# A change to a kernel

A Trainium2 kernel in Tile for eight cores. Each change is traced through the code before it is run; then its result is given, and at the end why.

## The inputs

From the reference program:

~~~python
kernel_name = 'mk_flamingo_gated_d1_seqx_r4_d4dccf'
~~~

The reference program's inputs, by name, type and shape, before any split over the cores:

~~~text
x: bfloat16 [4, 512, 512]
ctx_2048: bfloat16 [4, 1601, 512]
g_xattn: bfloat16 [1]
g_ffn: bfloat16 [1]
L0_ffn_w_gate: bfloat16 [512, 2048]
L0_ffn_w_up: bfloat16 [512, 2048]
L0_ffn_w_down: bfloat16 [2048, 512]
~~~

## The kernel

This version passes the check below.

~~~python
from contextlib import ExitStack
import numpy as np
import ml_dtypes
from concourse import bass, mybir
BF = mybir.dt.bfloat16
F32 = mybir.dt.float32
U16 = mybir.dt.uint16
ALU = mybir.AluOpType
ACT = mybir.ActivationFunctionType
ENG = mybir.EngineType
PSUM = bass.MemoryType.PSUM
SCALE = 1.0 / float(np.sqrt(32.0))
NKC = 13
def input_shard_spec():
    return {
        "x": (("core_a", "core_b"), None, None),
        "ctx_2048": (("core_a", "core_b"), None, None),
    }
def mask_table():
    p = np.arange(128)[:, None]
    pos = np.arange(128)
    loc = (3 - pos // 32) * 32 + pos % 32
    tabs = []
    for par in range(2):
        vis = lambda t: (p <= 2 * t[None, :] + par + 1).astype(np.float32)
        m = [np.tile(vis((loc + 32)[96:]), (1, 4)), np.tile(vis((loc - 32)[:96]), (1, 4)), np.tile(vis((loc - 96)[:32]), (1, 4))]
        tabs.append(np.concatenate(m, 1))
    return np.stack(tabs).astype(ml_dtypes.bfloat16)
def kernel(tc, ins, outs):
    nc = tc.nc
    x, ctx = ins["x"], ins["ctx_2048"]
    wg, wu, wd = ins["L0_ffn_w_gate"], ins["L0_ffn_w_up"], ins["L0_ffn_w_down"]
    out = outs[0]
    pid = nc.partition_id()
    par = nc.snap(pid % 2)
    table = nc.inline_tensor(mask_table(), name="masks")
    eye = nc.inline_tensor(np.eye(128, dtype=np.float32).astype(ml_dtypes.bfloat16), name="eye")
    with ExitStack() as es:
        one = es.enter_context(tc.tile_pool(name="one", bufs=1))
        ppool = es.enter_context(tc.tile_pool(name="pp", bufs=2))
        work = es.enter_context(tc.tile_pool(name="work", bufs=2))
        ps2 = es.enter_context(tc.tile_pool(name="ps2", bufs=2, space=PSUM))
        ps1 = es.enter_context(tc.tile_pool(name="ps1", bufs=1, space=PSUM))
        es.enter_context(tc.manual_schedule(engines={ENG.PE, ENG.Activation, ENG.DVE, ENG.SP}))
        xin = one.tile([128, 2, 2, 512], BF, name="xin")
        xv = x.rearrange("o (b a r two) d -> a r (o b) two d", b=2, a=4, two=2)
        C = one.tile([128, NKC, 512], BF, name="C")
        cv = ctx.rearrange("o s d -> (o s) d")
        ident = one.tile([128, 128], BF, name="ident")
        def load_x(eng, b, a):
            eng.dma_start(out=xin[32 * a:32 * a + 32, b], in_=xv[3 - a][:, b])
        def load_c(eng, a, b):
            eng.dma_start(out=C[:, a:b, :], in_=cv[a * 128:b * 128, :].rearrange("(k p) d -> p k d", p=128))
        load_x(nc.sync, 0, 0)
        load_x(nc.scalar, 0, 1)
        load_x(nc.sync, 0, 2)
        load_x(nc.scalar, 0, 3)
        load_c(nc.sync, 0, 2)
        nc.scalar.dma_start(out=ident[:], in_=eye[:])
        load_c(nc.sync, 2, 4)
        load_c(nc.scalar, 4, 6)
        cst = one.tile([128, 640], BF, name="cst")
        mh = one.tile([128, 1], F32, name="mh")
        nc.gpsimd.memset(mh[:], -0.5)
        zero = one.tile([128, 512], BF, name="zero")
        nc.vector.memset(zero[:], 0.0)
        warm2 = one.tile([128, 2], F32, name="warm2")
        nc.scalar.activation(warm2[:], zero[:, 0:2], ACT.Tanh)
        load_c(nc.sync, 6, 8)
        load_c(nc.sync, 8, 10)
        load_c(nc.sync, 10, 12)
        nc.gpsimd.memset(C[64:128, 12, :], 0.0)
        nc.sync.dma_start(out=C[:65, 12, :], in_=cv[1536:1601, :])
        for a in range(4):
            load_x(nc.sync, 1, a)
        nc.gpsimd.dma_start(out=cst[:], in_=table[:][bass.ds(par, 1)].rearrange("o p f -> (o p) f"))
        gx = one.tile([128, 2], BF, name="gx")
        nc.sync.dma_start(out=gx[:, 0:1], in_=ins["g_xattn"][:].partition_broadcast(128))
        nc.sync.dma_start(out=gx[:, 1:2], in_=ins["g_ffn"][:].partition_broadcast(128))
        Wg = one.tile([128, 4, 2048], BF, name="Wg")
        Wu = one.tile([128, 4, 2048], BF, name="Wu")
        Wd = one.tile([128, 4, 4, 512], BF, name="Wd")
        wgv = wg.rearrange("(k p) i -> p k i", p=128)
        wuv = wu.rearrange("(k p) i -> p k i", p=128)
        wdv = wd.rearrange("(s p c) d -> p s c d", p=128, c=4)
        for s in range(2):
            nc.sync.dma_start(out=Wg[:, 2 * s:2 * s + 2, :], in_=wgv[:, 2 * s:2 * s + 2, :])
            nc.sync.dma_start(out=Wu[:, 2 * s:2 * s + 2, :], in_=wuv[:, 2 * s:2 * s + 2, :])
        for s in range(2):
            nc.sync.dma_start(out=Wd[:, 2 * s:2 * s + 2], in_=wdv[:, 2 * s:2 * s + 2])
        V1 = one.tile([128, NKC, 16, 33], BF, name="V1")
        KT = one.tile([128, 4, NKC * 128], BF, name="KT")
        QT = one.tile([128, 4, 2, 4, 128], BF, name="QT")
        nc.vector.memset(QT[:], 0.0)
        nc.gpsimd.memset(V1[:, 0:12, :, 32:33], 1.0)
        nc.gpsimd.memset(V1[:, 12, :, 32:33], 0.0)
        nc.gpsimd.memset(V1[0:65, 12, :, 32:33], 1.0)
        P12 = [one.tile([128, 4, 128], BF, name=f"P12_{i}") for i in range(2)]
        tg = one.tile([128, 2], F32, name="tg")
        def v1_copy(k0, k1):
            nc.gpsimd.tensor_copy(V1[:, k0:k1, :, 0:32], C[:, k0:k1, :].rearrange("p k (h d) -> p k h d", d=32))
        def rsqrt(v, name):
            ve = work.tile([128, 1], F32, name=name + "e")
            nc.vector.tensor_scalar(out=ve[:], in0=v, scalar1=1e-5, scalar2=None, op0=ALU.add)
            r = work.tile([128, 1], F32, name=name + "r")
            rsqrt.last = nc.gpsimd.tensor_tensor(out=r[:], in0=ve[:], in1=mh[:], op=ALU.pow)
            return r
        def ln1(b):
            st = work.tile([128, 6], F32, name="st")
            mv = work.tile([128, 2], F32, name="mv")
            nc.vector.bn_stats(st[:], xin[:, b, bass.ds(par, 1), :].rearrange("p o d -> p (o d)"))
            nc.vector.bn_aggr(mv[:], st[:])
            r = rsqrt(mv[:, 1:2], f"ln1{b}")
            xn = work.tile([128, 512], BF, name="xn")
            nc.vector.tensor_scalar(out=xn[:], in0=xin[:, b, bass.ds(par, 1), :].rearrange("p o d -> p (o d)"), scalar1=mv[:, 0:1], scalar2=r[:, 0:1],
                                    op0=ALU.subtract, op1=ALU.mult)
            return xn
        def q_transposes(xn):
            tp = ps2.tile([128, 4, 128], BF, name="tp", tag="AV")
            for k in range(4):
                nc.tensor.transpose(tp[:, k, :], xn[:, k * 128:(k + 1) * 128], ident[:])
            return tp
        def k_transposes(i):
            n = min(2, NKC - 2 * i)
            T = ps1.tile([128, 2, 4, 128], BF, name="T", tag="GU"[i % 2])
            for kk in range(n):
                for hc in range(4):
                    nc.tensor.transpose(T[:, kk, hc, :], C[:, 2 * i + kk, hc * 128:(hc + 1) * 128], ident[:])
            return T
        def k_evac(i, T, lo, hi, eng):
            n = min(2, NKC - 2 * i)
            src = T[:, 0:n, lo:hi].rearrange("p k c f -> p c k f")
            dst = KT[:, lo:hi, 2 * i * 128:(2 * i + n) * 128].rearrange("p c (k f) -> p c k f", k=n)
            if eng is nc.scalar:
                nc.scalar.copy(dst, src)
            else:
                eng.tensor_copy(dst, src)
        x1 = [one.tile([128, 512], F32, name=f"x1_{b}") for b in range(2)]
        st2 = [one.tile([128, 4, 6], F32, name=f"st2_{b}") for b in range(2)]
        rc = one.tile([128, 2, 16, 1], F32, name="rc")
        steps = [(b, hc, g) for b in range(2) for hc in range(4) for g in range((10 + 2 * b) // 2)]
        Ptile, AVtile = {}, {}
        def step_scores(t):
            b, hc, g = steps[t]
            last = 8 + 2 * b
            if g == 0:
                Ptile[b, hc] = ppool.tile([128, 12, 512], BF, name="P")
            P = Ptile[b, hc]
            S = ps2.tile([128, 2, 512], F32, name="S", tag="S")
            for h in range(2):
                k = 2 * g + h
                if k <= last:
                    nc.tensor.matmul(S[:, h, :], KT[:, hc, k * 128:(k + 1) * 128], QT[:, hc, b].rearrange("p j q -> p (j q)"),
                                     start=True, stop=True)
                else:
                    nc.tensor.matmul(S[:, h, 0:384], KT[:, hc, k * 128:(k + 1) * 128], QT[:, hc, b, :, 0:96],
                                     start=True, stop=True, skip_group_check=True)
                    nc.tensor.matmul(S[:, h, 384:512], KT[:, hc, (k + 1) * 128:(k + 2) * 128], QT[:, hc, b, :, 0:32],
                                     start=True, stop=True, skip_group_check=True)
            nc.scalar.activation(P[:, 2 * g:2 * g + 2, :], S[:], ACT.Exp, scale=SCALE)
            if 2 * g == last:
                pa = P[:, last].rearrange("p (h q) -> p h q", h=4)[:, :, 96:128]
                nc.vector.tensor_tensor(out=pa, in0=pa, in1=cst[:, 0:128].rearrange("p (h q) -> p h q", h=4), op=ALU.mult)
                pb = P[:, last + 1, 0:384]
                nc.vector.tensor_tensor(out=pb, in0=pb, in1=cst[:, 128:512], op=ALU.mult)
                z = P12[hc % 2]
                nc.vector.tensor_tensor(out=z[:, :, 0:32], in0=P[:, last + 1, 384:512].rearrange("p (h q) -> p h q", h=4),
                                        in1=cst[:, 512:640].rearrange("p (h q) -> p h q", h=4), op=ALU.mult)
        def step_values(t):
            b, hc, g = steps[t]
            last = 8 + 2 * b
            if g == 0:
                AVtile[b, hc] = ps2.tile([128, 4, 33], F32, name="AV")
            AV, P, z = AVtile[b, hc], Ptile[b, hc], P12[hc % 2]
            for k in (2 * g, 2 * g + 1) if 2 * g < last else (last, last + 1, last + 2):
                for hh in range(4):
                    n = 128
                    if k <= last:
                        lhs = P[:, k, hh * 128:(hh + 1) * 128]
                    elif k == last + 1:
                        lhs, n = P[:, k, hh * 96:(hh + 1) * 96], 96
                    else:
                        lhs = z[:, hh, :]
                    nc.tensor.matmul(AV[0:n, hh, :], lhs, V1[:, k, hc * 4 + hh, :], start=(k == 0 and hh == 0),
                                     stop=(k == last + 2), skip_group_check=True)
            if 2 * g == last:
                r = rc[:, b, hc * 4:hc * 4 + 4]
                nc.vector.reciprocal(r, AV[:, :, 32:33])
                o1 = work.tile([128, 4, 32], F32, name="o1")
                nc.vector.tensor_tensor(out=o1[:], in0=AV[:, :, 0:32], in1=r.to_broadcast([128, 4, 32]), op=ALU.mult)
                sl = slice(hc * 128, (hc + 1) * 128)
                nc.vector.scalar_tensor_tensor(out=x1[b][:, sl], in0=o1[:].rearrange("p h d -> p (h d)"), scalar=tg[:, 0:1],
                                               in1=xin[:, b, bass.ds(par, 1), sl].rearrange("p o d -> p (o d)"), op0=ALU.mult, op1=ALU.add)
                nc.vector.bn_stats(st2[b][:, hc, :], x1[b][:, sl])
        hT, hs = {}, {}
        def ffn_in(b):
            m2 = work.tile([128, 2], F32, name="m2")
            nc.vector.bn_aggr(m2[:], st2[b][:])
            r2 = rsqrt(m2[:, 1:2], "ln2")
            h2 = work.tile([128, 512], BF, name="h2")
            nc.vector.tensor_scalar(out=h2[:], in0=x1[b][:], scalar1=m2[:, 0:1], scalar2=r2[:, 0:1],
                                    op0=ALU.subtract, op1=ALU.mult)
            return h2
        def ffn_transpose(b, h2):
            tp = ps1.tile([128, 4, 128], BF, name="tp2", tag="G")
            for k in range(4):
                nc.tensor.transpose(tp[:, k, :], h2[:, k * 128:(k + 1) * 128], ident[:])
            hT[b] = work.tile([128, 4, 128], BF, name="hT")
            nc.vector.tensor_copy(hT[b][:], tp[:])
            hs[b] = work.tile([128, 4, 4, 128], BF, name="hs")
        def gate_up(b, s, wide, post):
            if wide:
                GU = ps2.tile([128, 2, 4, 128], F32, name="GU", tag="S")
                G, U = GU[:, 0], GU[:, 1]
            else:
                G = ps1.tile([128, 4, 128], F32, name="G", tag="G")[:]
                U = ps1.tile([128, 4, 128], F32, name="U", tag="U")[:]
            h = work.tile([128, 4, 128], BF, name="h")
            a = work.tile([128, 4, 128], BF, name="a")
            a1 = work.tile([128, 4, 128], F32, name="a1")
            th = work.tile([128, 4, 128], BF, name="th")
            M = work.tile([128, 2, 128], BF, name="M")
            m = work.tile([128, 2, 128], BF, name="m")
            t1 = work.tile([128, 2, 128], BF, name="t1")
            th2 = work.tile([128, 1, 128], BF, name="th2")
            ge = work.tile([128, 4, 128], BF, name="ge")
            silu = b == 1
            def p0():
                if silu:
                    nc.scalar.activation(a1[:], G, ACT.Silu)
                else:
                    nc.scalar.activation(th[:], G, ACT.Tanh, scale=0.5)
            def p1():
                if not silu:
                    nc.vector.scalar_tensor_tensor(out=a1[:], in0=th[:], scalar=1.0, in1=G, op0=ALU.add, op1=ALU.mult)
            def p2():
                nc.vector.tensor_tensor(out=h[:], in0=a1[:], in1=U, op=ALU.mult)
                if silu:
                    nc.scalar.activation(a[:], h[:], ACT.Abs)
                else:
                    nc.vector.tensor_scalar(out=a[:].bitcast(U16), in0=h[:].bitcast(U16), scalar1=0x7FFF, scalar2=None, op0=ALU.bitwise_and)
            def p3():
                nc.vector.tensor_tensor(out=M[:], in0=a[:, 0:2, :], in1=a[:, 2:4, :], op=ALU.max)
                nc.vector.tensor_tensor(out=m[:], in0=a[:, 0:2, :], in1=a[:, 2:4, :], op=ALU.min)
                nc.vector.tensor_tensor(out=t1[:, 0, :], in0=M[:, 0, :], in1=M[:, 1, :], op=ALU.min)
                nc.vector.tensor_tensor(out=t1[:, 1, :], in0=m[:, 0, :], in1=m[:, 1, :], op=ALU.max)
                nc.vector.tensor_tensor(out=th2[:, 0, :], in0=t1[:, 0, :], in1=t1[:, 1, :], op=ALU.max)
            def p4():
                nc.vector.tensor_tensor(out=ge[:], in0=a[:], in1=th2[:].to_broadcast([128, 4, 128]), op=ALU.is_ge)
                nc.vector.tensor_tensor(out=hs[b][:, s], in0=ge[:], in1=h[:], op=ALU.mult)
            for ps, W in ((G, Wg), (U, Wu)):
                for c in range(4):
                    for k in range(4):
                        nc.tensor.matmul(ps[:, c, :], W[:, k, 512 * s + c:512 * s + 512:4], hT[b][:, k, :],
                                         start=(k == 0), stop=(k == 3), skip_group_check=True)
                    if c == 3:
                        if W is Wg:
                            post("g", p0, p1)
                        else:
                            post("u", p2, p3, p4)
                    yield
        def down(b, Y, s, lo, hi):
            for c in range(4):
                nc.tensor.matmul(Y[:, lo:hi], hs[b][:, s, c, :], Wd[:, s, c, lo:hi], start=(s == 0 and c == 0), stop=(s == 3 and c == 3))
        def send(res, n, name):
            every = one.tile([128, 8, n], BF, name="every" + name)
            with tc.collective(replica_groups=[list(range(8))], shared_outs=[every[:]], sems=1) as cc:
                inc = cc.remote_dma_broadcast_einops(every[:], res, remote_sem=cc.sems[0], repeat="R p f -> S p R f")
                cc.wait_inc(cc.sems[0], inc, acquire=[every[:]])
            return every
        def store(b, every, lo, hi):
            ov = out.rearrange("b (g a r two) d -> g a r b two d", g=2, a=4, two=2)
            for a in range(4):
                src = every[32 * a:32 * a + 32, :, 0:hi - lo].rearrange("p (b t) d -> p b t d", t=2)
                if hi - lo == 512:
                    nc.sync.dma_start(out=ov[b, 3 - a].rearrange("r b t d -> r b (t d)"), in_=src.rearrange("p b t d -> p b (t d)"))
                else:
                    for t, eng in enumerate((nc.sync, nc.scalar)):
                        eng.dma_start(out=ov[b, 3 - a][:, :, t, lo:hi], in_=src[:, :, t, :])
        wp = ps1.tile([128, 4, 128], F32, name="wp", tag="U")
        for i in range(12):
            nc.tensor.matmul(wp[:].rearrange("p a b -> p (a b)"), zero[:, 0:128], zero[:], start=True, stop=True)
        xn0 = ln1(0)
        ins0 = rsqrt.last.ins
        T = k_transposes(0)
        k_evac(0, T, 0, 1, nc.scalar)
        tp = q_transposes(xn0)
        for j in range(4):
            r = slice(32 * j, 32 * j + 32)
            nc.vector.tensor_copy(QT[r, 0, 0, j, :], tp[r, 0])
        step_scores(0)
        T1 = k_transposes(1)
        k_evac(1, T1, 0, 1, nc.vector)
        step_scores(1)
        k_evac(1, T1, 1, 4, nc.vector)
        k_evac(0, T, 1, 4, nc.vector)
        with tc.issue_after(ins0):
            for i in range(7):
                v1_copy(2 * i, min(2 * i + 2, NKC))
                if i == 3:
                    for q in P12:
                        nc.gpsimd.memset(q[:], 0.0)
        T2 = k_transposes(2)
        k_evac(2, T2, 0, 4, nc.vector)
        for j in range(4):
            r = slice(32 * j, 32 * j + 32)
            nc.vector.tensor_copy(QT[r, 1:4, 0, j, :], tp[r, 1:4])
        n = len(steps)
        late = None
        filler = iter(())
        h2 = {}
        agenda = {}
        now = [0]
        def post(kind, *fs):
            t = now[0]
            if kind == "g":
                agenda.setdefault(t + 1, []).append(fs[0])
                agenda.setdefault(t + 2, []).append(fs[1])
            else:
                for i, f in enumerate(fs):
                    agenda.setdefault(t + 2 + i, []).append(f)
        credit = 0.0
        for t in range(n):
            now[0] = t
            for f in agenda.pop(t, []):
                f()
            if t + 3 <= 6:
                Tn = k_transposes(t + 3)
                k_evac(t + 3, Tn, 0, 4, nc.vector)
            if t + 2 < n:
                step_scores(t + 2)
            if late is not None:
                step_values(late)
                late = None
            b, hc, g = steps[t]
            if 2 * g == 8 + 2 * b:
                late = t
            else:
                step_values(t)
            if t == 3:
                nc.scalar.activation(tg[:], gx[:], ACT.Tanh)
                nc.vector.tensor_scalar(out=tg[:, 1:2], in0=tg[:, 1:2], scalar1=0.5, scalar2=None, op0=ALU.mult)
            if t == 5:
                xn1 = ln1(1)
            if t == 7:
                tp = q_transposes(xn1)
                for j in range(4):
                    r = slice(32 * j, 32 * j + 32)
                    nc.vector.tensor_copy(QT[r, :, 1, j, :], tp[r])
            if t == 21:
                h2[0] = ffn_in(0)
            if t == 23:
                ffn_transpose(0, h2[0])
                def fill0():
                    for s in range(4):
                        yield from gate_up(0, s, False, post)
                filler = fill0()
            if t >= 24:
                credit += 1.35
                while credit >= 1:
                    next(filler, None)
                    credit -= 1
        now[0] = n
        step_values(late)
        for f in agenda.pop(n, []):
            f()
        for _ in filler:
            pass
        h2[1] = ffn_in(1)
        for t in sorted(agenda):
            for f in agenda[t]:
                f()
        Y0 = ps2.tile([128, 512], F32, name="Y0", tag="AV")
        for s in range(3):
            down(0, Y0, s, 0, 512)
        ffn_transpose(1, h2[1])
        down(0, Y0, 3, 0, 512)
        res0 = one.tile([128, 512], BF, name="res0")
        nc.vector.scalar_tensor_tensor(out=res0[:], in0=Y0[:], scalar=tg[:, 1:2], in1=x1[0][:], op0=ALU.mult, op1=ALU.add)
        ev0 = send(res0[:], 512, "0")
        store(0, ev0, 0, 512)
        nc.vector.tensor_scalar(out=tg[:, 1:2], in0=tg[:, 1:2], scalar1=2.0, scalar2=None, op0=ALU.mult)
        held = []
        def post1(kind, *fs):
            fs[0]()
            if kind == "u":
                for f in held:
                    f()
                held[:] = [fs[2]]
                fs[1]()
        for s in range(4):
            for _ in gate_up(1, s, True, post1):
                pass
        held[0]()
        Y1 = [ps2.tile([128, 512], F32, name=f"Y1{i}", tag="AV") for i in range(2)]
        for q in range(4):
            for i in range(2):
                down(1, Y1[i], q, 256 * i, 256 * i + 256)
        res1 = one.tile([128, 2, 256], BF, name="res1")
        for i in range(2):
            sl = slice(256 * i, 256 * i + 256)
            nc.vector.scalar_tensor_tensor(out=res1[:, i], in0=Y1[i][:, sl], scalar=tg[:, 1:2], in1=x1[1][:, sl], op0=ALU.mult, op1=ALU.add)
            ev = send(res1[:, i], 256, f"1{i}")
            store(1, ev, 256 * i, 256 * i + 256)
~~~

## The check

Each version is built for the chip and then run in the instruction-level simulator with its race detector on. The run must end, and the outputs must be finite and agree with the reference within bounds. A version can fail by a data race, a semaphore race, a deadlock, NaN or inf, wrong values, a read of memory that it has not written, or a refusal by the build. The simulator fills memory that was never written with NaN and refuses most reads of bytes that still belong to an earlier tile. Tile gives a tile its slot at its first write; tiles of one tag take their slots in the order in which the code first writes them, while other ready work may be reordered; a deadlock over slots is found when the kernel is built.

## Change 1, to the kernel above

~~~diff
--- before.py
+++ after.py
@@ -277,34 +277,31 @@
                 else:
                     for t, eng in enumerate((nc.sync, nc.scalar)):
                         eng.dma_start(out=ov[b, 3 - a][:, :, t, lo:hi], in_=src[:, :, t, :])
-        wp = ps1.tile([128, 4, 128], F32, name="wp", tag="U")
-        for i in range(12):
-            nc.tensor.matmul(wp[:].rearrange("p a b -> p (a b)"), zero[:, 0:128], zero[:], start=True, stop=True)
+        wp = ps2.tile([128, 512], F32, name="wp", tag="S")
+        for i in range(10):
+            nc.tensor.matmul(wp[:], zero[:, 0:128], zero[:], start=True, stop=True)
         xn0 = ln1(0)
         ins0 = rsqrt.last.ins
-        T = k_transposes(0)
-        k_evac(0, T, 0, 1, nc.scalar)
+        T = [k_transposes(0), k_transposes(1)]
+        k_evac(0, T[0], 0, 1, nc.scalar)
+        k_evac(0, T[0], 1, 4, nc.scalar)
+        k_evac(1, T[1], 0, 1, nc.vector)
+        k_evac(1, T[1], 1, 4, nc.scalar)
         tp = q_transposes(xn0)
         for j in range(4):
             r = slice(32 * j, 32 * j + 32)
             nc.vector.tensor_copy(QT[r, 0, 0, j, :], tp[r, 0])
+        T2 = k_transposes(2)
         step_scores(0)
-        T1 = k_transposes(1)
-        k_evac(1, T1, 0, 1, nc.vector)
         step_scores(1)
-        k_evac(1, T1, 1, 4, nc.vector)
-        k_evac(0, T, 1, 4, nc.vector)
+        k_evac(2, T2, 0, 1, nc.vector)
+        k_evac(2, T2, 1, 4, nc.vector)
         with tc.issue_after(ins0):
             for i in range(7):
                 v1_copy(2 * i, min(2 * i + 2, NKC))
                 if i == 3:
                     for q in P12:
                         nc.gpsimd.memset(q[:], 0.0)
-        T2 = k_transposes(2)
-        k_evac(2, T2, 0, 4, nc.vector)
-        for j in range(4):
-            r = slice(32 * j, 32 * j + 32)
-            nc.vector.tensor_copy(QT[r, 1:4, 0, j, :], tp[r, 1:4])
         n = len(steps)
         late = None
         filler = iter(())
@@ -324,11 +321,18 @@
             now[0] = t
             for f in agenda.pop(t, []):
                 f()
+            if t + 2 < n and t != 2:
+                step_scores(t + 2)
             if t + 3 <= 6:
                 Tn = k_transposes(t + 3)
-                k_evac(t + 3, Tn, 0, 4, nc.vector)
-            if t + 2 < n:
-                step_scores(t + 2)
+                k_evac(t + 3, Tn, 0, 1, nc.vector)
+                if t == 2:
+                    step_scores(t + 2)
+                k_evac(t + 3, Tn, 1, 4, nc.vector)
+            if t == 0:
+                for j in range(4):
+                    r = slice(32 * j, 32 * j + 32)
+                    nc.vector.tensor_copy(QT[r, 1:4, 0, j, :], tp[r, 1:4])
             if late is not None:
                 step_values(late)
                 late = None
@@ -340,9 +344,9 @@
             if t == 3:
                 nc.scalar.activation(tg[:], gx[:], ACT.Tanh)
                 nc.vector.tensor_scalar(out=tg[:, 1:2], in0=tg[:, 1:2], scalar1=0.5, scalar2=None, op0=ALU.mult)
-            if t == 5:
+            if t == 6:
                 xn1 = ln1(1)
-            if t == 7:
+            if t == 10:
                 tp = q_transposes(xn1)
                 for j in range(4):
                     r = slice(32 * j, 32 * j + 32)
~~~

### Trace

1. The diff, hunk by hunk.
 - Warm-up: `wp` moves from `ps1` tag "U" to `ps2` tag "S", shape [128, 512] F32 (one bank), 10 matmuls instead of 12.
 - Prologue: both `k_transposes(0)` and `k_transposes(1)` run first. Three evacuations go to `nc.scalar` and one to `nc.vector`. T2's transposes precede `step_scores(0)`, and its evacuation is split on DVE after `step_scores(1)`. The late QT copy for 1:4 is removed here.
 - Loop: `step_scores(t + 2)` moves ahead of `k_transposes(t + 3)` except at t = 2, the evacuation is split 0:1 and 1:4, and the QT 1:4 copy lands at t = 0.
 - `ln1(1)` moves from t = 5 to t = 6, and `q_transposes(xn1)` from t = 7 to t = 10.

2. PSUM space. Tag "AV" holds two tiles of one bank, tag "S" two of [128, 2, 512] F32 = 4096 B = two banks, "G" and "U" one bank each: 2 + 4 + 1 + 1 = 8 banks. `wp` is 2048 B inside a 4096 B slot, since a tag is sized to its largest tile. The total stays at 8. Each warm-up matmul writes 512 fp32, exactly one bank, the most the Trainium skill's PSUM page allows one output. `zero` is written by `nc.vector.memset(zero[:], 0.0)` before.

3. Order on tag "S": wp, S(0), S(1), S(2). S(1) needs wp's slot. Nobody reads wp, so its release depends only on its own matmuls, which precede on PE. S(2), in trip t = 0, needs S(0) back, which takes exp(0) on ACT. Behind its DMA issues, ACT's queue ahead of exp(0) is the Tanh, then `k_evac(0, T[0], 0, 1, nc.scalar)`, `k_evac(0, T[0], 1, 4, nc.scalar)` and `k_evac(1, T[1], 1, 4, nc.scalar)`. All three wait only on transposes issued earlier on PE. No cycle.

4. Could T1's two readers collide? `k_evac(1, T[1], 0, 1, nc.vector)` and `k_evac(1, T[1], 1, 4, nc.scalar)` read one bank from two engines, which the Trainium skill's PSUM page says raises a collision even for two reads. Tile, however, serializes any same-bank pair of two engines within a tensor, so the ACT copy waits for the DVE copy. That DVE copy stands behind ln1(0), which waits for Pool's `pow`. Pool's `pow` needs only `ve` and `mh`. The ACT copy is therefore delayed, not stuck. T0 is read by ACT alone.

5. Is the wider ACT copy legal? Source T[:, 0:2, 1:4] rearranged is [128, 3, 2, 128] bf16 in PSUM; destination is KT in SBUF with the same dims, three free dims. ScalarE may read any dtype from PSUM at its element size, and it writes SBUF here. Legal.

6. Tags "G" and "U": T0 G, T1 U, T2 G, T3 U, T4 G, T5 U, T6 G. T2's transposes on PE wait for both ACT copies of T0, which do not depend on T2. T3 at t = 0 waits for T1's DVE and ACT copies, both issued before the loop. T4 at t = 1 waits for `k_evac(2, ...)` on DVE, issued before the loop. T5 at t = 2 waits for T3's split copies from t = 0, and T6 at t = 3 for T4's from t = 1. Each wait points back in program order.

7. Are KT columns written before they are read? Steps 0 to 4 are b = 0, hc = 0, g = 0..4, and step u reads blocks 2u and 2u+1.
 - step_scores(0) reads blocks 0, 1 from T0; step_scores(1) blocks 2, 3 from T1. Both hc = 0 evacuations precede in the code.
 - t = 0: step_scores(2) reads blocks 4, 5, written by `k_evac(2, T2, 0, 1, nc.vector)` before the loop.
 - t = 1: step_scores(3) reads blocks 6, 7 from T3, evacuated at t = 0.
 - t = 2: step_scores(4) has last = 8. Block 8 comes from T4 (t = 1). For k = 9 the else arm reads block 9 and `KT[:, hc, (k + 1) * 128:(k + 2) * 128]`, block 10, which belongs to T5. An early call would read unwritten KT here. The guard `t != 2` skips it, and the inner `if t == 2` runs it after `k_evac(t + 3, Tn, 0, 1, nc.vector)` with t + 3 = 5. That copy writes blocks 10 and 11 for hc = 0. Written in time.
 - t = 3: step_scores(5) is hc = 1, g = 0, reading blocks 0, 1 of hc 1, which `k_evac(0, T[0], 1, 4, nc.scalar)` wrote.
 - Step 9 (called at t = 7) reads hc 1, block 10, evacuated at the end of t = 2. In b = 1 the last group reads block 12 from T6, t = 3.

8. Is step_scores called exactly once per step? The first call covers t = 0, 1, 3, ..., n − 3; the inner one covers t = 2, since 2 + 3 <= 6. With n = 44 the prologue supplies 0 and 1 and the loop 2 to 43. Complete.

9. QT. `QT[r, 0, 0, j, :]` is written before step_scores(0). `QT[r, 1:4, 0, j, :]` is written at t = 0, and its first reader is step_scores(5) at t = 3. QT for b = 1 is written at t = 10; its first reader is step 20, called at t = 18. The unwritten quadrants come from `nc.vector.memset(QT[:], 0.0)`.

10. Tag "AV", two slots. First writes: tp (prologue), AV(0,0) at t = 0, AV(0,1) at t = 5, AV(0,2) at t = 10, the second tp at t = 10, AV(0,3) at t = 15. AV(0,1) needs tp released; its last readers are DVE's copies at t = 0. AV(0,2) needs AV(0,0), read out when `late` 4 runs at t = 5. The second tp takes the slot of AV(0,1). Is that one free at t = 10? `step_values(late)` with late = 9 runs earlier in the same trip, and its DVE readers are issued before tp's copies. PE waits there for DVE, and DVE waits only on matmuls already issued. AV(0,3) at t = 15 finds `late` 14 already executed. Had tp been placed before that `late`, three tiles would compete; it is not.

11. DVE at t = 2: the hc 0 copy of T5, then the masks waiting on exp(4), then the 1:4 copy. exp(4) waits on PE's scores, which follow T5's transposes and the hc 0 copy. PE's next work, values(2), needs V1 and P of step 2, not the 1:4 copy. The mask writing `P12[0]` needs Pool's memset after `v1_copy` 3. Those copies need only C, whose loads are issued long before. No loop closes.

12. `ppool` holds two P tiles. P(0,2) is first written at t = 8 by step 10, after P(0,0)'s last read by `late` 4 at t = 5. P(0,3) at t = 13 follows `late` 9 at t = 10.

13. `ln1(1)` at t = 6 and its use at t = 10: `xn` has two slots and only two users, so xn1 survives the gap. `rsqrt.last` was saved as `ins0` before, so `issue_after(ins0)` is unaffected. The removed names `T1` and the old single `T` have no remaining user.

14. Weighing: no fault was found. The riskiest new access is step_scores(4)'s read of KT block 10, closed by the `t == 2` branch after `k_evac(t + 3, Tn, 0, 1, nc.vector)`. Next is the shared read of T1's bank, ordered by Tile. A pass is forecast; the small remaining doubt lies in the mixed-size tag "S" and the T1 bank.

Verdict before the run: it passes the check (chance of passing: 90 in 100).

### Result

The version passed the check.

## Why change 1 passed

A near version read memory that it had not written, or went out of bounds:

~~~text
concourse.bass_interp.WorkerFailure: Worker process crashed during simulation: 1 (exit code 1), 2 (exit code 1), 3 (exit code 1), 4 (exit code 1), 5 (exit code 1), 6 (exit code 1), 7 (exit code 1), 8 (exit code 1)
Worker 1 raised RuntimeError: Attempt to read data for sbuf tensor KT_175 (id: 18) accessed memory that's uninitialized
(The other workers' errors are in this exception's `raised`, and on stderr.)
~~~

From that version to this one:

~~~diff
--- before.py
+++ after.py
@@ -322,9 +322,11 @@
             for f in agenda.pop(t, []):
                 f()
-            if t + 2 < n:
+            if t + 2 < n and t != 2:
                 step_scores(t + 2)
             if t + 3 <= 6:
                 Tn = k_transposes(t + 3)
                 k_evac(t + 3, Tn, 0, 1, nc.vector)
+                if t == 2:
+                    step_scores(t + 2)
                 k_evac(t + 3, Tn, 1, 4, nc.vector)
             if t == 0:
~~~

The weakest place is `step_scores(4)`, the last group of b = 0, hc = 0 (g = 4, `last` = 8). Its else arm reads two blocks. One is block 9; the other is `KT[:, hc, (k + 1) * 128:(k + 2) * 128]`, which is block 10. Block 10 belongs to `k_transposes(5)`, which the loop runs only at t = 2, the very trip that issues these scores.

The old loop ran `k_transposes` and `k_evac` before `step_scores(t + 2)`, so block 10 was written in the same trip before its read. The change moves the scores ahead, which is safe at t = 0 (blocks 4 and 5, from T2), t = 1 (blocks 6 and 7, from T3) and t = 3 (hc 1, blocks 0 and 1). At t = 2 it is not.

The guard `t != 2` and the inner call after `k_evac(t + 3, Tn, 0, 1, nc.vector)` keep that trip right. Without them, the near version stopped with "KT_175 ... accessed memory that's uninitialized". The message names the tensor but not the instruction. The reader is the block 10 matmul: the differing lines alter only that trip's order, and of the blocks that `step_scores(4)` reads, 8 and 9 were already written at t = 1.

The rule comes from the code and the message: a reader needs a write that stands earlier in the code. Tile orders accesses that exist; it does not supply a later write.

On a chip. No chip run of this version is shown, and a pass in the simulator leaves that open.

The trace in hindsight. The forecast was right. Step 7 decided it: it named block 10, T5 and the guard, which is the place where the near version failed. Step 8's count holds: 20 + 24 = 44 steps, each scored once.

Step 3 is false in "All three wait only on transposes issued earlier on PE": `k_evac(1, T[1], 1, 4, nc.scalar)` also waits for the DVE copy of the same bank, as step 4 says.

Step 10 is false in "three tiles would compete": AV(0,0) is read out at t = 5, so a `tp` placed before either `late` would leave two live tiles.

Step 11 is too narrow in "Those copies need only C": `with tc.issue_after(ins0):` also queues them behind Pool's `pow` of `ln1(0)`. That closes no loop, since this `pow` needs only `ve` and `mh`.

The pass settles, for the simulator, the doubts over tag "S" and T1's bank.

To carry over. When a software-pipelined loop moves a consumer ahead of its producer, list the blocks each early trip reads, including an extra block such as `k + 1` in the last group, and find each one's write earlier in the code.
